# A change to a kernel

A Trainium2 kernel in raw Bass. Each change is traced through the code before it is run; then its result is given, and at the end why.

## The inputs

From the reference program:

~~~python
kernel_name = 'mk_gnn_preln_d2_gnn_r8_d3d61d'
~~~

The reference program's inputs, by name, type and shape:

~~~text
x: float32 [1250, 1024]
src: int32 [20000]
dst: int32 [20000]
edge_weight: float32 [20000]
L0_gnn_wenc: float32 [500, 1024]
L0_gnn_benc: float32 [500]
L0_gnn_wdec: float32 [1024, 500]
L0_gnn_bdec: float32 [1024]
L0_gnn_conv_weight: float32 [500, 500]
L0_gnn_lin_weight: float32 [500, 500]
L1_gnn_W: float32 [1024, 1024]
L1_gnn_b: float32 [1024]
~~~

## The kernel

This version passes the check below. Parts that the changes do not touch are left out, as marked.

~~~python
from contextlib import ExitStack
import concourse.bass as bass
from concourse import mybir
ALU = mybir.AluOpType
ACT = mybir.ActivationFunctionType
AX = mybir.AxisListType.X
F32 = mybir.dt.float32
F32R = mybir.dt.float32r
F16 = mybir.dt.float16
BF16 = mybir.dt.bfloat16
I32 = mybir.dt.int32
U32 = mybir.dt.uint32
NODES, D, F, EDGES = 1250, 1024, 500, 20000
P = 128
T = 10
KD = D // P
KF = 4
FP = KF * P
B = 2 * P
NB = 5
S = 500
NS = 3
W = 25
NW = NODES // W
WS = S // W
WC = W * T
SUB = 5
SD = W // SUB
KC = SD * T
ROWS = NODES // SD
EP = 125
RG = ROWS // EP
ALIGN = 16
ROW = 128
HC = EDGES // ALIGN // EP
CH = EDGES // EP
RING = 3
UNITS = 4
STG = 4
XBANKS = 6
LATE = 2
XRING = 6
WPARTS = 3
LAG = 2
SIGS = 4
FIRST = 6
AHEAD = 2
OPEN = 4.0
PAIR = 2
HSCALE = 1024.0
MAGIC = 12582912.0
EPS = 1e-5
KEY, SLO, W1, W2, W3 = range(5)
NODESP = P * T
HK = KD // 2
LEFTS = 4
ZCOLS = 2 * P * NB
PRODUCTS = (
# ... lines 59 to 66 left out
NP = len(PRODUCTS)
FINAL = {out: p for p, (_, _, out) in enumerate(PRODUCTS)}
CHAIN = {p: max([q for q in range(p) if PRODUCTS[q][1] == PRODUCTS[p][1]], default=None) for p in range(NP)}
LEFT_SUMS = {2: ((0, 0), (1, 0), (0, 0)), 4: ((0, 1), (0, 1), (0, 0)), 5: ((0, 0), (1, 1), (0, 0))}
RIGHTS = (
# ... lines 72 to 79 left out
NK = len(RIGHTS) - 2
RIGHT_AT = ((1, 2), (1, 13), (13, 14), (24, 24), (None, 25), (None, 34), (None, 36))
TRADES = ((0, 2), (1, None), (2, 3), (None, 4), (3, None), (4, 5), (None, 6))
def tile_rows(t):
    return min(P, NODES - P * t)
def feat_rows(f):
    return min(P, F - P * f)
def block_cols(b):
    return min(B, NODES - B * b)
def agg_cols(n):
    return min(S, NODES - S * n)
def schedule():
    def turn(b):
        return [("t", b, q) for q in range(KD // 2)]
    def statistics(b):
        return [("stats", 2 * b), ("stats", 2 * b + 1), ("var", 2 * b, 2 * b + 2), ("scale", 2 * b, 2 * b + 2)]
    def norms(b):
        return [("norm", 2 * b), ("norm", 2 * b + 1)]
    def encoder(b):
        return [("e", b, f) for f in range(KF)]
    def mix(*lists):
        return [s for _, _, s in sorted(((j + 0.5) / len(l), i, s) for i, l in enumerate(lists) for j, s in enumerate(l))]
# ... lines 102 to 107 left out
    steps = statistics(0)[:3] + [("starts",), ("idents",)] + statistics(0)[3:] + norms(0) + statistics(1)[:3] + cut_we[:1]
# ... lines 109 to 123 left out
    def due(w):
        return w + OPEN * (NW - w) / NW
# ... lines 126 to 140 left out
            if len(late) > LAG:
                steps += [("lo", *late.pop(0))]
        if s[0] != "end":
            steps += [s]
            if i >= begin:
                spent += s[0] in ("e", "g", "swl")
        if s[0] in ("e", "g", "t", "edges"):
            late += [s]
        if len(late) > LAG:
            steps += [("lo", *late.pop(0))]
    steps += [("lo", *g) for g in late]
    steps += [("general",)]
    for n in range(NS):
        if n:
            steps += [("swl", n, f) for f in range(KF)]
        units = [("unit", n, k) for k in range(T)]
        steps += units[:AHEAD] + (opening[2:] if n == 0 else [])
        for k in range(T):
            steps += units[k + AHEAD:k + AHEAD + 1]
            steps += [("sk", n, k)]
            if n == 0:
                steps += [("degree", k)] + ([("flip", k)] if k < T - 2 else [])
            if (n, k) == (1, 0):
                steps += [("degrees",), ("flip", T - 2), ("flip", T - 1), ("load", "wd")]
            if n == NS - 1 and k % 2 == 0 and k // 2 < KF:
                steps += [("cut", "wd", k // 2)]
        if n + 1 < NS:
            steps += [("raw", n + 1)]
        steps += [("s", n)]
    for t in range(T):
        steps += [("p", t), ("stats1", t), ("roots1", t), ("norm1", t)]
        if t:
            steps += [("h1lo", t - 1)]
    steps += [("h1lo", T - 1), ("load", "w1")]
    steps += [("layer1",), ("bias",)]
    shares = [("share", t) for t in range(T)]
    products = [(p, b) for p in range(NP) for b in range(NB)]
    for b in range(NB):
        for f in range(KD):
            steps += [("z", b, f)]
# ... lines 181 to 193 left out
    steps += [("trade",)]
    for i, (p, b) in enumerate(products):
        steps += [("sum", *s) for s in products[i + LEFTS:i + LEFTS + 1] if s[0] in LEFT_SUMS]
        steps += [("left", *s) for s in products[i + LEFTS - 1:i + LEFTS]]
        steps += [("o", p, b)]
        if b == NB - 1 and p + 2 < NP:
            steps += [("fetch", p + 2)]
    return steps
def build(nc, x, edge_rows, heads_dst, nat_src, nat_dst, nat_w,
          wenc, benc, wdec, wconv, wlin, w1, b1, out):
    adj = nc.dram_tensor("adj_scratch", (P, NW, WC), F32).ap()
    rest = nc.dram_tensor("rest_scratch", (P, T, NODES), F16).ap()
    kept = nc.dram_tensor("right_scratch", (NK, P, 2, HK, D // 2), F32).ap()
    STEPS = schedule()
    banks_of, before_in_bank, accs, frees, his, last, turns = {}, {}, {}, {}, {}, {}, {}
    def bank_for(g, first, n):
        i = turns.get((first, n), 0)
        turns[first, n] = i + 1
        banks_of[g] = first + i % n
        before_in_bank[g] = last.get(banks_of[g])
        last[banks_of[g]] = g
    dense = (0, XBANKS)
    for s in STEPS:
        if s[0] == "p":
            dense = (0, 8)
        if s[0] == "swl":
            bank_for(("s", s[1], s[2]), *dense)
        elif s[0] in ("t", "e", "g", "z", "bias", "edges"):
            bank_for(s, *dense)
        elif s[0] == "o":
            if CHAIN[s[1]] is None:
                bank_for(s, *dense)
            else:
                banks_of[s] = banks_of["o", CHAIN[s[1]], s[2]]
                last[banks_of[s]] = s
        elif s[0] == "p":
            for i in range(2):
                bank_for((*s, i), *dense)
        if s[0] in ("t", "e", "g", "z", "bias", "s", "p", "o", "edges"):
            parts = {"s": KF, "p": 2}.get(s[0])
            for g in [s] if parts is None else [(*s, i) for i in range(parts)]:
                accs[g] = len(accs)
                if s[0] != "z":
                    frees[g] = len(frees)
                if s[0] in ("t", "g", "s"):
                    his[g] = len(his)
    nth = {(p, b): p * NB + b for p in range(NP) for b in range(NB)}
    sums = {s: i + 1 for i, s in enumerate([s for s in STEPS if s[0] in ("fold", "sum")])}
    mixes = {s[1:]: i + 1 for i, s in enumerate([s for s in STEPS if s[0] == "mix"])}
    made = {p: i for i, (p, _, _) in enumerate(RIGHTS)}
    cuts = {s: i for i, s in enumerate([s for s in STEPS if s[0] == "cut"])}
    with ExitStack() as ctx:
        base = (nc.sbuf_base + 31) // 32 * 32
        def at(name, shape, dt, off):
            n = 1
            for s in shape[1:]:
                n *= s
            assert base + off + n * (2 if dt in (F16, BF16) else 4) <= nc.sbuf_usable_end, name
            return nc.alloc_sbuf_tensor_at(name, shape, dt, offset=base + off)
        def sem(name):
            return ctx.enter_context(nc.semaphore(name))
        top = [0]
        def small(name, shape, dt):
            n = 1
            for s in shape[1:]:
                n *= s
            off = top[0]
            top[0] += (n * (2 if dt in (F16, BF16) else 4) + 31) // 32 * 32
            return at(name, shape, dt, off)
        kkey = small("kkey", [128, ROWS, 2], BF16)
        skey = small("skey", [128, ROWS, 2], BF16)
        wq = small("wq", [128, ROWS, WPARTS, 2], BF16)
        iota_s = small("iota_s", [128, 128], BF16)
        a2_rest = at("a2_rest", [P, T, B], F16, 0)
        assert top[0] >= T * B * 2
        iota_k = small("iota_k", [128, WC], BF16)
        ident = small("ident", [128, 128], F32)
        ident16 = small("ident16", [128, 128], F16)
        identb = small("identb", [128, 128], BF16)
        lane = small("lane", [128, 128], F32)
        pcol = small("pcol", [128, 1], F32)
        ones = small("ones", [128, 2], F32)
        ones16 = small("ones16", [128, 1], F16)
        benc_c = small("benc_c", [P, KF], F32)
        stats = small("stats", [P, 2, 2, 6], F32)
        mv = small("mv", [P, T, 2], F32)
        std = small("std", [P, T], F32)
# ... lines 281 to 283 left out
        dsq = small("dsq", [P, T], F32)
        dis = small("dis", [P, T], F32)
        dis_s = small("dis_s", [P, T], F32)
        dis_u = small("dis_u", [P, T], F32)
        dis16 = small("dis16", [P, T, 2], F16)
        csum = small("csum", [P, T], F32)
        cb = small("cb", [P, T], F32)
# ... lines 291 to 296 left out
        missed = small("missed", [1, 1], I32)
        dacc = small("dacc", [P, WC], F32)
        R_HT = (top[0] + 31) // 32 * 32
        R_C = R_HT + 40000
        R_H0T = R_HT + 4 * KD * ZCOLS + 4 * 8192 + 1024
        R_STG = R_H0T + 32768
        R_RAW = R_STG + 4000 + SIGS * B * 4
        R_G = R_RAW + 20000
        R_OX = R_G + 40960
        R_X = R_OX + (RING * SUB * (256 + 8 * KC) + 31) // 32 * 32
        R_END = R_X + 4 * 4096
        assert R_C + 32768 <= R_H0T and base + R_END <= nc.sbuf_usable_end, (base + R_END, nc.sbuf_usable_end)
        hT = [at(f"hT{i}", [P, KF, NODES], F32R, R_HT + 20000 * i) for i in range(2)]
        cnt = at("cnt", [P, T, NODESP], F16, R_C)
# ... lines 311 to 317 left out
        edges = at("edges", [EP, RG, 3, ROW], I32, R_RAW)
# ... lines 319 to 322 left out
        firsts = at("firsts", [EP, ROWS], F16, R_RAW + 11008)
        before = at("before", [EP, HC, ROWS], F16, R_C)
        wc = [at(f"wc{i}", [P, KF, F], F32R, R_X + 8000 * i) for i in range(2)]
        g_ = [at(f"g{i}", [P, T, F], F32R, R_G + 20000 * i) for i in range(2)]
        wl = [at(f"wl{i}", [P, KF, F], F32R, R_H0T + 8000 * i) for i in range(2)]
        units = [at(f"unit{i}", [P, UNITS, S], F32R, R_H0T + 16384 + 8000 * i) for i in range(2)]
        gen_i = [at(f"gen_i{i}", [EP, CH], I32, R_H0T + 16384 + 640 * i) for i in range(2)]
        gen = [at(f"gen{i}", [EP, CH], F32, R_H0T + 16384 + 640 * (2 + i)) for i in range(13)]
        gen16 = at("gen16", [EP, CH], BF16, R_H0T + 16384 + 640 * 15)
        gen_src = [at(f"gen_src{i}", [EP, 128], BF16, R_OX + 256 * i) for i in range(1 + WPARTS)]
        gen_key = at("gen_key", [EP, WC], BF16, R_OX + 1024)
        rest16 = [at(f"rest16_{i}", [P, WC], F16, R_STG + 2016 + 512 * i) for i in range(2)]
        raw = at("raw", [P, WS, T, W], F32, R_RAW)
        a2 = at("a2", [P, T, NODESP], F16, R_OX)
        st = hT
        wd = [at("wd_hi", [P, KF, D], F32R, R_C + 16384), at("wd_lo", [P, KF, D], F32R, R_C)]
        x1_at = [4096 * i for i in range(4)] + [R_RAW - R_H0T + 3616 + 4096 * i for i in range(4)] + [R_RAW - R_H0T - 480, 16384]
        x1 = [at(f"x1_{t}", [P, D], F32, R_H0T + o) for t, o in enumerate(x1_at)]
        relu1 = at("relu1", [P, 2, D], F32, R_H0T + 20480)
        b1_bc = at("b1_bc", [P, D], F32, R_H0T + 29696)
        bt = at("bt", [P, D], F32, R_H0T + 33792)
        assert R_H0T + 58368 <= R_G
        h1 = [at("h1_hi", [P, T, D], F16, R_G), at("h1_lo", [P, T, D], F16, R_G + 20480)]
        zs = at("zs", [P, KD, ZCOLS], F32, R_HT)
        right_at = R_HT + 4 * KD * ZCOLS
# ... lines 348 to 360 left out
        bank = [ctx.enter_context(nc.psum_tensor(f"bank{i}", [128, 512], F32)) for i in range(8)]
# ... lines 362 to 390 left out
        loops_in = sem("loops_in")
        flipped = sem("flipped")
# ... lines 393 to 405 left out
        dis_ready = sem("dis_ready")
        acc_ready = sem("acc_ready")
        hi_ready = sem("hi_ready")
        bank_free = sem("bank_free")
# ... lines 410 to 418 left out
        deg_sums = sem("deg_sums")
        dsq_ready = sem("dsq_ready")
        rstd_ready = sem("rstd_ready")
        relu_ready = sem("relu_ready")
        wl_used = sem("wl_used")
        unit_hi = sem("unit_hi")
        unit_ready = sem("unit_ready")
        unit_used = sem("unit_used")
        h1_hi_ready = sem("h1_hi_ready")
        h1_ready = sem("h1_ready")
        cb_ready = sem("cb_ready")
        bt_ready = sem("bt_ready")
        xo_ready = sem("xo_ready")
        rest_in = sem("rest_in")
        rest_used = sem("rest_used")
        rest_again = sem("rest_again")
        gen_rest = sem("gen_rest")
        gen_in = sem("gen_in")
        gen_fields = sem("gen_fields")
        gen_pair = sem("gen_pair")
        gen_used = sem("gen_used")
        gen_stage = sem("gen_stage")
        gen_out = sem("gen_out")
        gen_deg = sem("gen_deg")
        block = ctx.enter_context(nc.Block())
        def acc_done(eng, g):
            eng.wait_ge(acc_ready, accs[g] + 1)
        def hi_done(eng, g):
            eng.wait_ge(hi_ready, his[g] + 1)
        def read_done(eng, g):
            if g[0] == "z":
                eng.wait_ge(zs_ready, KD * g[1] + g[2] + 1)
            else:
                eng.wait_ge(bank_free, frees[g] + 1)
        def cut_done(eng, name, k):
            eng.wait_ge(cut_ready[name], k + 1)
        def cut_lo(eng, ops, s):
            raw_w, parts = cut_of[s[1]]
            eng.wait_ge(cut_hi, cuts[s] + 1)
            ops.tensor_tensor(parts[1][:, s[2], :], raw_w[:, s[2], :], parts[0][:, s[2], :].bitcast(F32),
                              ALU.subtract).then_inc(cut_ready[s[1]], 1)
        def loaded(eng, name, k):
            eng.wait_ge(we_in[k * 2 // KD] if name == "we" else cut_in[name], 16)
        def side(b, place):
            t, h = place
            return zs[:, HK * h:HK * (h + 1), P * (2 * b + t):P * (2 * b + t + 1)]
        def slot_of(i):
            return (i + 1) % 2
        def left_free(eng, p, b):
            i = nth[p, b] - LEFTS
            if i >= 0:
                acc_done(eng, ("o", i // NB, i % NB))
        @block.sync
        def _(sp):
            def rows(a, t):
                return a[P * t:P * t + tile_rows(t), :]
            def load_raw(n, done):
                sp.dma_start(raw[:, 0:agg_cols(n) // W, :, :].rearrange("p w s d -> p w (s d)"),
                             adj[:, WS * n:WS * n + agg_cols(n) // W, :]).then_inc(done, 16)
            sp.dma_start(heads_i[:], heads_dst).then_inc(heads_in, 16)
            for t in range(XRING):
                sp.dma_start(h0[t][0:tile_rows(t), :], rows(x, t)).then_inc(x_in[t], 16)
                if t == 3:
                    for i in range(2):
# ... lines 483 to 485 left out
            for s in STEPS:
# ... lines 487 to 490 left out
                elif s[0] == "general":
                    for i in range(STG):
                        sp.wait_ge(stage_out[i], 16 * len(range(i, NW, STG)))
                    sp.wait_ge(missed_ready, 1)
                    m = sp.value_load(missed[0:1, 0:1], min_val=0, max_val=1)
# ... lines 496 to 504 left out
                elif s[0] == "t" and s[2] == KD // 2 - 1:
                    acc_done(sp, s)
                    for t in range(2 * s[1] + XRING, min(2 * s[1] + XRING + 2, T)):
                        sp.dma_start(h0[t % XRING][0:tile_rows(t), :], rows(x, t)).then_inc(x_in[t], 16)
                elif s == ("load", "wc"):
                    acc_done(sp, ("t", NB - 1, KD // 2 - 1))
# ... lines 511 to 515 left out
                    def fourth(h):
                        return w1[512 * h[0]:512 * (h[0] + 1), 512 * h[1]:512 * (h[1] + 1)].rearrange("(k p) f -> p k f", p=P)
                    def bring(i):
                        _, first, minus = RIGHTS[i]
                        sp.dma_start(whole[slot_of(i)][:], fourth(first)).then_inc(w1_in[i], 16)
                        if minus and minus != "before":
                            sp.dma_start(second[slot_of(i)][:], fourth(minus)).then_inc(w1_in[i], 16)
# ... lines 523 to 533 left out
                elif s[0] == "fetch":
                    p = s[1]
                    acc_done(sp, ("o", p - 2, NB - 1))
                    sp.dma_start(both[p % 2][:].bitcast(F32), kept[made[p]]).then_inc(kept_in[p], 16)
                elif s[0] == "raw":
                    n = s[1]
                    if n:
                        sp.wait_ge(unit_ready, T * n)
                    else:
                        for i in range(STG):
                            sp.wait_ge(stage_out[i], 16 * len(range(i, WS, STG)))
                    load_raw(n, raw_in[n])
                elif s[0] == "flip":
                    k = s[1]
                    if k == 0:
                        sp.wait_ge(stage_ready, NW)
                        acc_done(sp, ("g", T - 1))
                        sp.wait_ge(blank, 1)
                    sp.wait_ge(loops_in, k + 1)
                    sp.dma_start(a2[:, :, P * k:P * (k + 1)], cnt[:, k, :], transpose=True).then_inc(flipped, 16)
                elif s == ("load", "wd"):
                    sp.wait_ge(deg_sums, 1)
                    sp.wait_ge(flipped, 16 * T)
                    sp.dma_start(cut_of["wd"][0][:], wdec.rearrange("(k p) f -> p k f", p=P)).then_inc(cut_in["wd"], 16)
                elif s == ("s", NS - 1):
                    sp.wait_ge(wl_used, NS)
                    for t in range(T):
                        if t == 4:
                            sp.wait_ge(unit_ready, T * NS)
                        if t == T - 1:
                            acc_done(sp, ("s", NS - 1, KF - 1))
                        sp.dma_start(x1[t][0:tile_rows(t), :], rows(x, t)).then_inc(xb_in[t], 16)
                    sp.dma_start(b1_bc[:], b1.broadcast_to([P, D])).then_inc(b1_in, 16)
                elif s[0] == "layer1":
                    read_done(sp, ("p", T - 1, 1))
                    m = sp.value_load(missed[0:1, 0:1], min_val=0, max_val=1)
                    with sp.If(m != 0):
                        for b in range(NB):
                            if b:
                                sp.wait_ge(rest_used, b)
                            sp.dma_start(a2_rest[:, :, 0:block_cols(b)], rest[:, :, B * b:B * b + block_cols(b)]).then_inc(rest_in, 16)
                            sp.wait_ge(rest_in, 16 * (b + 1))
                    sp.wait_ge(stage_ready, NW)
                elif s[0] == "o":
                    p, b = s[1:]
                    t, i = PRODUCTS[p][2]
                    if FINAL[t, i] == p:
                        half = slice(512 * i, 512 * (i + 1))
                        read_done(sp, s)
                        sp.dma_start(rows(out, 2 * b + t)[:, half], x1[2 * b + t][0:tile_rows(2 * b + t), half]).then_inc(out_done, 16)
            sp.wait_ge(out_done, 16 * 2 * T)
        @block.gpsimd
        def _(pool):
            def iota(o, pattern, first, step):
                nc.gpsimd.iota(o, pattern, base=first, channel_multiplier=step,
                               allow_small_or_imprecise_dtypes=True).then_inc(iotas, 1)
            iota(lane[:], [[1, 128]], 0, 0)
            iota(pcol[:], [[0, 1]], 0, 1)
# ... lines 592 to 599 left out
            nc.gpsimd.memset(minus_half[:], -0.5).then_inc(iotas, 1)
            pool.wait_ge(iotas, 11)
            nc.gpsimd.memset(hT[0][96:128, KF - 1, :].bitcast(F32), 1.0).then_inc(bias_rows, 1)
            nc.gpsimd.memset(hT[1][96:128, KF - 1, :].bitcast(F32), 0.0).then_inc(bias_rows, 1)
            pool.wait_ge(bias_rows, 2)
            for s in STEPS:
                if s[0] == "starts":
                    pool.wait_ge(starts_ready, 1)
                    for j in range(RG):
                        nc.gpsimd.indirect_dma_start(edges[:, j, :, :].rearrange("p f e -> p (f e)"), None, edge_rows,
                                                     bass.IndirectOffsetOnAxis(ap=start[:, j:j + 1], axis=0)).then_inc(rows_in, 16)
                    nc.gpsimd.memset(cnt[:, :, NODES:NODESP], 0.0).then_inc(blank, 1)
                elif s[0] == "var":
                    t0, t1 = s[1:]
                    pool.wait_ge(var_ready, t0 // 2 + 1)
                    nc.gpsimd.tensor_tensor(std[:, t0:t1], dis[:, t0:t1], minus_half[:, 0:t1 - t0], ALU.pow).then_inc(power_ready, 1)
                elif s[0] == "general":
                    pool.wait_ge(missed_ready, 1)
                    m = pool.value_load(missed[0:1, 0:1], min_val=0, max_val=1)
                    with pool.If(m != 0):
                        pool.wait_ge(stage_ready, NW)
                        nc.gpsimd.memset(dacc[:], 0.0).then_inc(gen_deg, 1)
                        with pool.Fori(0, NW) as w:
                            pool.wait_ge(gen_deg, w + 1)
                            pool.wait_ge(gen_stage, 3 * w + 3)
                            nc.gpsimd.tensor_tensor(dacc[:], dacc[:], stage[:, 1, :], ALU.add).then_inc(gen_deg, 1)
                        pool.wait_ge(gen_deg, NW + 1)
                    pool.wait_ge(stage_ready, NW)
                elif s == ("load", "w1"):
                    acc_done(pool, ("p", T - 1, 1))
                    nc.gpsimd.memset(zs[:, :, NODES:ZCOLS], 0.0).then_inc(pad_ready, 1)
                elif s[0] == "z" and s[2] == 0:
                    b = s[1]
                    m = pool.value_load(missed[0:1, 0:1], min_val=0, max_val=1)
                    with pool.If(m != 0):
                        acc_done(pool, ("z", b - 1, KD - 1) if b else ("bias",))
                        nc.gpsimd.dma_start(a2_rest[:, :, 0:block_cols(b)], rest[:, :, B * b:B * b + block_cols(b)]).then_inc(rest_again, 16)
                        pool.wait_ge(rest_again, 16 * (b + 1))
                    pool.wait_ge(stage_ready, NW)
                elif s[0] == "share":
                    t = s[1]
                    n = tile_rows(t)
                    pool.wait_ge(bt_ready, t + 1)
                    pool.wait_ge(h1_ready, T)
                    nc.gpsimd.tensor_tensor(x1[t][0:n, :], x1[t][0:n, :], bt[0:n, :], ALU.add).then_inc(xo_ready, 1)
        @block.scalar
        def _(act):
            act.wait_ge(iotas, 11)
            nc.scalar.activation(csum[:, 0:1], epsc[:], ACT.Sigmoid)
            for s in STEPS:
# ... lines 650 to 655 left out
                elif s[0] == "roots1":
                    t = s[1]
                    n = tile_rows(t)
                    act.wait_ge(mv_ready, T + t + 1)
                    nc.scalar.activation(std[0:n, t:t + 1], mv[0:n, t:t + 1, 1], ACT.Sqrt, bias=epsc[0:n, :]).then_inc(std_ready, 1)
                elif s[0] == "degrees":
                    act.wait_ge(deg_sums, 1)
                    nc.scalar.activation(dsq[:], deg[:], ACT.Sqrt).then_inc(dsq_ready, 1)
                elif s[0] == "cut":
                    raw_w, parts = cut_of[s[1]]
                    loaded(act, s[1], s[2])
                    nc.scalar.copy(parts[0][:, s[2], :], raw_w[:, s[2], :]).then_inc(cut_hi, 1)
                elif s[0] == "t":
                    b, q = s[1:]
# ... lines 670 to 673 left out
                    nc.scalar.copy(h0T[b % 2][0][:, 2 * q:2 * q + 2, 0:n],
                                   bank[banks_of[s]][:, 0:2 * B].rearrange("p (k n) -> p k n", k=2)[:, :, 0:n]).then_inc(hi_ready, 1)
                elif s[0] == "e":
                    b, f = s[1:]
# ... lines 678 to 686 left out
                    nc.scalar.activation(sig[0:m, i, 0:n], bank[banks_of[s]][0:m, 0:n], ACT.Sigmoid,
                                         bias=benc_c[0:m, f:f + 1]).then_inc(sig_ready, 1)
                elif s[0] == "g":
                    t = s[1]
                    n = tile_rows(t)
                    acc_done(act, s)
                    nc.scalar.copy(g_[0][0:n, t, :], bank[banks_of[s]][0:n, 0:F]).then_inc(hi_ready, 1)
                elif s[0] == "parts":
                    act.wait_ge(rows_in, 16 * RG)
# ... lines 696 to 698 left out
                    nc.scalar.copy(df, edges[:, :, 1, :])
                    nc.scalar.copy(sf, edges[:, :, 0, :]).then_inc(parts_ready, 1)
                elif s[0] == "edges":
                    act.wait_ge(cap_acc, 1)
# ... lines 703 to 705 left out
                elif s[0] == "win":
                    w = s[1]
                    act.wait_ge(pair_used, w + 1)
                    o = wbank[w % 2][:, 0:2 * WC].rearrange("p (i c s d) -> p c i s d", i=SUB, c=2, s=T)
                    nc.scalar.copy(cnt[:, :, W * w:W * w + W].rearrange("p s (i d) -> p i s d", i=SUB), o[:, 0]).then_inc(cnt_ready, 1)
                    if w >= STG:
                        act.wait_ge(stage_out[w % STG], 16 * (w // STG))
                    nc.scalar.copy(stage[:, w % STG, :].rearrange("p (s i d) -> p i s d", s=T, i=SUB), o[:, 1]).then_inc(stage_ready, 1)
                elif s[0] == "general":
                    act.wait_ge(missed_ready, 1)
                    m = act.value_load(missed[0:1, 0:1], min_val=0, max_val=1)
                    with act.If(m != 0):
                        for i in range(STG):
                            act.wait_ge(stage_out[i], 16 * len(range(i, NW, STG)))
                        act.wait_ge(stage_ready, NW)
                        with act.Fori(0, NW) as w:
# ... lines 722 to 798 left out
        def _(dve):
            chain = [0]
            v = nc.vector
            def link(ins):
                chain[0] += 1
                ins.then_inc(vec, 1)
                dve.wait_ge(vec, chain[0])
            def divide(o, tmp, a, n):
                link(v.tensor_scalar(tmp, a, 1.0 / n, -(n - 1) / (2.0 * n), ALU.mult, ALU.add))
                link(v.tensor_scalar(o, tmp, MAGIC, MAGIC, ALU.add, ALU.subtract))
            def statistics(t, src, n, rows):
                for i in range(2):
                    if n > 1 and i == 0:
                        dve.wait_ge(mv_ready, n - 1)
                    ins = v.bn_stats(stats[0:rows, t % 2, i, :], src[:, 512 * i:512 * (i + 1)])
                link(ins)
                v.bn_aggr(mv[0:rows, t, :], stats[0:rows, t % 2, :, :].rearrange("p a b -> p (a b)")).then_inc(mv_ready, 1)
            def norm1(t):
                n = tile_rows(t)
                dve.wait_ge(mv_ready, T + t + 1)
                dve.wait_ge(std_ready, t + 1)
                r, m = rstd[0:n, t:t + 1], nbias[0:n, t:t + 1]
                link(v.reciprocal(r, std[0:n, t:t + 1]))
                link(v.tensor_tensor(r, r, dis_s[0:n, t:t + 1], ALU.mult))
                v.scalar_tensor_tensor(m, mv[0:n, t, 0:1], -1.0, r, ALU.mult, ALU.mult).then_inc(rstd_ready, 1)
# ... lines 824 to 831 left out
            for s in STEPS:
# ... lines 833 to 920 left out
                elif s[0] == "general":
                    dve.wait_ge(missed_ready, 1)
                    m = dve.value_load(missed[0:1, 0:1], min_val=0, max_val=1)
                    with dve.If(m != 0):
# ... lines 925 to 927 left out
                        def glink(ins):
                            n[0] += 1
                            ins.then_inc(gen_fields, 1)
                            dve.wait_ge(gen_fields, n[0])
# ... lines 932 to 945 left out
                        def keyed(m_, rel, hi_, width):
                            v.tensor_scalar(a, rel, 0.0, None, ALU.is_ge).then_inc(gen_fields, 1)
                            dve.wait_ge(gen_fields, m_ + 1)
                            v.scalar_tensor_tensor(a, rel, float(width), a, ALU.is_lt, ALU.mult).then_inc(gen_fields, 1)
                            dve.wait_ge(gen_fields, m_ + 2)
                            v.scalar_tensor_tensor(d_, hi_, float(width), rel, ALU.mult, ALU.add).then_inc(gen_fields, 1)
                            dve.wait_ge(gen_fields, m_ + 3)
                            v.scalar_tensor_tensor(key, d_, 1.0, a, ALU.add, ALU.mult).then_inc(gen_fields, 1)
# ... lines 954 to 968 left out
                        n1 = n0 + 5 * NW
                        v.tensor_scalar(a, df, 1.0 / P, -(P - 1) / (2.0 * P), ALU.mult, ALU.add).then_inc(gen_fields, 1)
                        dve.wait_ge(gen_fields, n1 + 1)
                        v.tensor_scalar(shi, a, MAGIC, MAGIC, ALU.add, ALU.subtract).then_inc(gen_fields, 1)
                        dve.wait_ge(gen_fields, n1 + 2)
                        v.scalar_tensor_tensor(slo, shi, -float(P), df, ALU.mult, ALU.add).then_inc(gen_fields, 1)
                        dve.wait_ge(gen_fields, n1 + 3)
                        v.tensor_scalar(c_, sf, 0.0, None, ALU.add).then_inc(gen_fields, 1)
# ... lines 977 to 1003 left out
                elif s[0] == "s":
                    n = s[1]
                    c = agg_cols(n)
                    for f in range(KF):
# ... lines 1008 to 1010 left out
                        v.tensor_tensor(st[1][0:m, f, S * n:S * n + c], bank[banks_of[g]][0:m, 0:c],
                                        st[0][0:m, f, S * n:S * n + c].bitcast(F32), ALU.subtract).then_inc(bank_free, 1)
                elif s[0] == "degree":
                    k = s[1]
                    dve.wait_ge(cnt_ready, NW)
                    v.tensor_reduce(deg[:, k:k + 1], cnt[:, k, 0:NODES], AX, ALU.add).then_inc(deg_parts, 1)
                    n = tile_rows(k)
                    dve.wait_ge(deg_parts, k + 1)
                    v.tensor_tensor(cnt[:, k, P * k:P * k + n], cnt[:, k, P * k:P * k + n], ident16[:, 0:n], ALU.add).then_inc(loops_in, 1)
                elif s[0] == "degrees":
                    m = dve.value_load(missed[0:1, 0:1], min_val=0, max_val=1)
                    with dve.If(m != 0):
                        dve.wait_ge(gen_deg, NW + 1)
                        v.tensor_reduce(deg[:], dacc[:].rearrange("p (s d) -> p s d", d=W), AX, ALU.add).then_inc(gen_deg, 1)
                        dve.wait_ge(gen_deg, NW + 2)
                    dve.wait_ge(deg_parts, T)
                    v.tensor_scalar(deg[:], deg[:], 1.0, None, ALU.add).then_inc(deg_sums, 1)
                    dve.wait_ge(dsq_ready, 1)
                    link(v.reciprocal(dis[:], dsq[:]))
                    v.tensor_scalar(dis_u[:], dis[:], 1.0 / HSCALE, None, ALU.mult)
                    link(v.tensor_scalar(dis_s[:], dis[:], HSCALE, None, ALU.mult))
                    link(v.tensor_copy(dis16[:, :, 0], dis_s[:]))
                    v.tensor_tensor(dis16[:, :, 1], dis_s[:], dis16[:, :, 0], ALU.subtract).then_inc(dis_ready, 1)
                    dve.wait_ge(dis_ready, 1)
                elif s[0] == "p":
                    t = s[1]
                    n = tile_rows(t)
                    dve.wait_ge(xb_in[t], 16)
                    for i in range(2):
                        g = ("p", t, i)
                        half = slice(512 * i, 512 * (i + 1))
                        acc_done(dve, g)
                        v.tensor_tensor(x1[t][0:n, half], bank[banks_of[g]][0:n, :], x1[t][0:n, half], ALU.add).then_inc(bank_free, 1)
                elif s[0] == "stats1":
                    t = s[1]
                    read_done(dve, ("p", t, 1))
                    statistics(t, x1[t][0:tile_rows(t), :], T + t, tile_rows(t))
                elif s[0] == "norm1":
                    norm1(s[1])
                elif s[0] == "h1lo":
                    t = s[1]
                    n = tile_rows(t)
                    dve.wait_ge(relu_ready, T + t + 1)
                    dve.wait_ge(h1_hi_ready, t + 1)
                    v.tensor_tensor(h1[1][0:n, t, :], relu1[0:n, t % 2, :], h1[0][0:n, t, :], ALU.subtract).then_inc(h1_ready, 1)
                elif s[0] == "bias":
                    acc_done(dve, s)
                    pc = bank[banks_of[s]][:, 0:2 * T].rearrange("p (t i) -> p t i", i=2)
                    v.tensor_reduce(csum[:], pc, AX, ALU.add).then_inc(bank_free, 1)
                    read_done(dve, s)
                    v.tensor_tensor(cb[:], csum[:], dis_u[:], ALU.mult).then_inc(cb_ready, 1)
                elif s[0] == "fold":
                    b = s[1]
                    dve.wait_ge(zs_ready, KD * (b + 1))
                    if b == NB - 1:
                        dve.wait_ge(pad_ready, 1)
                    v.tensor_tensor(side(b, (1, 0)), side(b, (1, 0)), side(b, (1, 1)), ALU.add).then_inc(summed, 1)
                elif s[0] == "sum":
                    p, b = s[1:]
                    place, one, other = LEFT_SUMS[p]
                    dve.wait_ge(summed, sums[s] - 1)
                    v.tensor_tensor(side(b, place), side(b, one), side(b, other), ALU.subtract).then_inc(summed, 1)
                elif s[0] == "mix":
# ... lines 1074 to 1098 left out
                elif s[0] == "o":
# ... lines 1100 to 1107 left out
                    xs = x1[t][0:n, 512 * i:512 * (i + 1)]
                    v.scalar_tensor_tensor(xs, bank[banks_of[s]][0:n, :], dis_u[0:n, t:t + 1], xs, ALU.mult, ALU.add).then_inc(bank_free, 1)
        @block.tensor
        def _(pe):
            def take(g):
                if before_in_bank[g] is not None:
                    read_done(pe, before_in_bank[g])
                elif banks_of[g] >= XBANKS:
                    pe.wait_ge(stage_ready, NW)
                return bank[banks_of[g]]
            def product(o, lhs, rhs, first, last):
                pe.matmul(o, lhs[0], rhs[0], start=first, stop=False, skip_group_check=True)
                pe.matmul(o, lhs[0], rhs[1], start=False, stop=False, skip_group_check=True)
                return pe.matmul(o, lhs[1], rhs[0], start=False, stop=last, skip_group_check=True)
            def layer1_z(o, b, f, tiles, parts):
                c = block_cols(b)
                for k in tiles:
                    n = tile_rows(k)
                    pe.wait_ge(h1_ready, k + 1)
                    pe.wait_ge(flipped, 16 * T)
                    for part in parts:
                        if part:
                            pe.wait_ge(rest_again, 16 * (b + 1))
                        moving = a2_rest[0:n, k, 0:c] if part else a2[0:n, k, B * b:B * b + c]
                        for i in range(2):
                            ins = pe.matmul(o, h1[i][0:n, k, 128 * f:128 * (f + 1)], moving,
                                            start=(k == 0 and part == 0 and i == 0),
                                            stop=(k == T - 1 and part == parts[-1] and i == 1),
                                            skip_group_check=True)
                return ins
            def layer1(parts):
                for s in STEPS[STEPS.index(("layer1",)) + 1:]:
                    if s[0] == "bias":
                        o = take(s)
                        pe.wait_ge(dis_ready, 1)
                        pe.wait_ge(flipped, 16 * T)
                        for k in range(T):
                            n = tile_rows(k)
                            for t in range(T):
                                ins = pe.matmul(o[0:tile_rows(t), 2 * t:2 * t + 2], a2[0:n, k, P * t:P * t + tile_rows(t)],
                                                dis16[0:n, k, :], start=(k == 0 and t == 0), stop=(k == T - 1 and len(parts) == 1),
                                                skip_group_check=True)
                        if len(parts) > 1:
                            for b in range(NB):
                                pe.wait_ge(rest_in, 16 * (b + 1))
                                for k in range(T):
                                    n = tile_rows(k)
                                    for t in range(2 * b, 2 * b + 2):
                                        ins = pe.matmul(o[0:tile_rows(t), 2 * t:2 * t + 2],
                                                        a2_rest[0:n, k, P * (t - 2 * b):P * (t - 2 * b) + tile_rows(t)],
                                                        dis16[0:n, k, :], start=False, stop=(k == T - 1), skip_group_check=True)
                                if b < NB - 1:
                                    ins.then_inc(rest_used, 1)
                        ins.then_inc(acc_ready, 1)
                    elif s[0] == "z":
                        b, f = s[1:]
                        c = block_cols(b)
                        if b == 0 and f < FIRST:
                            if f == 0:
                                banks = []
                                for i in range(FIRST):
                                    banks += [take(("z", 0, i))]
                                    layer1_z(banks[i][:, 0:c], 0, i, range(T - LATE), parts)
                            ins = layer1_z(banks[f][:, 0:c], 0, f, range(T - LATE, T), parts)
                        else:
                            ins = layer1_z(take(s)[:, 0:c], b, f, range(T), parts)
                        ins.then_inc(acc_ready, 1)
                    elif s[0] == "o":
                        p, b = s[1:]
                        slot = nth[p, b] % LEFTS
                        if CHAIN[p] is None:
                            o = take(s)
                        else:
                            o = bank[banks_of[s]]
                            read_done(pe, ("o", CHAIN[p], b))
                        pe.wait_ge(left_ready, nth[p, b] + 1)
                        if p < 2:
                            pe.wait_ge(right_ready, HK * (made[p] + 1))
                        else:
                            pe.wait_ge(kept_in[p], 16)
                        for k in range(HK):
                            ins = product(o[:], [left[j][:, slot, k, :] for j in range(2)], [right[p % 2][j][:, k, :] for j in range(2)],
                                          CHAIN[p] is None and k == 0, k == HK - 1)
                        ins.then_inc(acc_ready, 1)
            pe.wait_ge(iotas, 11)
            pe.wait_ge(before_ready, 1)
# ... lines 1194 to 1198 left out
            for s in STEPS:
                if s[0] == "edges":
                    pe.wait_ge(fields_ready, 1)
                    for i, (o, c) in enumerate(((wbank[0], 0), (wbank[0], ROWS), (wbank[1], 0), (wbank[1], ROWS), (take(s), 0))):
# ... lines 1203 to 1205 left out
                        if i == 3:
                            ins.then_inc(fields_turned, 1)
                    ins.then_inc(acc_ready, 1)
                    pe.matmul(wbank[0][0:1, 2 * ROWS:2 * ROWS + 1], cap[:], ones[0:EP, 0:1], start=False, stop=True,
                              skip_group_check=True).then_inc(cap_acc, 1)
                elif s[0] == "win":
                    w = s[1]
# ... lines 1213 to 1224 left out
                elif s[0] == "t":
# ... lines 1226 to 1229 left out
                    for g, j in ahead + rest_of:
# ... lines 1231 to 1234 left out
                        for i in range(2):
                            k = 2 * g + i
                            ins = pe.transpose(into[:, B * i + P * j:B * i + P * j + n], h0[t % XRING][0:n, 128 * k:128 * (k + 1)],
                                               ident[0:n, 0:n])
                    ins.then_inc(acc_ready, 1)
                elif s[0] == "e":
                    b, f = s[1:]
# ... lines 1242 to 1246 left out
                    for k in range(KD if group else 0):
                        read_done(pe, ("t", b, k // 2))
                        cut_done(pe, "we", k)
                        for o, g in zip(os, group):
                            ins = product(o, [we[i][:, k, P * g:P * g + feat_rows(g)] for i in range(2)],
                                          [h0T[b % 2][i][:, k, 0:block_cols(b)] for i in range(2)], k == 0, k == KD - 1)
                            if k == KD - 1:
                                ins.then_inc(acc_ready, 1)
                elif s[0] == "g":
                    t = s[1]
# ... lines 1257 to 1269 left out
                        def pair(k, first):
                            pe.wait_ge(gen_pair, k + 1)
                            key, o = gen_key[:], wbank[0]
                            pe.matmul(o[:, 0:WC], gen_src[0][:], key, start=first, stop=False, skip_group_check=True)
                            for part in gen_src[1:]:
                                ins = pe.matmul(o[:, WC:2 * WC], part[:], key, start=False, stop=False, skip_group_check=True)
                            ins.then_inc(gen_used, 1)
                        def counted(k, first):
                            pe.wait_ge(gen_pair, k + NW * CH + 1)
                            pe.matmul(wbank[0][:, 0:WC], gen_src[0][:], gen_key[:], start=first, stop=False,
                                      skip_group_check=True).then_inc(gen_used, 1)
# ... lines 1281 to 1338 left out
def kernel(**inputs):
# ... lines 1340 to 1343 left out
    def rows(v, pad):
        v = np.concatenate([v, np.full(ROW + ALIGN, pad, v.dtype)]).view(np.int32)
        return np.lib.stride_tricks.sliding_window_view(v, ROW)[0:EDGES + ALIGN:ALIGN]
    def natural(v):
        return np.ascontiguousarray(v.reshape(EP, CH))
    def padded(v):
        return np.ascontiguousarray(np.concatenate([v, np.zeros((FP - len(v), *v.shape[1:]), v.dtype)]))
# ... lines 1351 to 1362 left out
    args = [nc.dram_tensor(n, v.shape, mybir.dt.from_np(v.dtype), kind="ExternalInput").ap() for n, v in arrays.items()]
    out = nc.dram_tensor("out", (NODES, D), F32, kind="ExternalOutput").ap()
# ... lines 1365 to 1368 left out
~~~

## The check

Each version is built for the chip and then run in the instruction-level simulator with its race detector on. The run must end, and the outputs must be finite and agree with the reference within bounds. A version can fail by a data race, a semaphore race, a deadlock, NaN or inf, wrong values, a read of memory that it has not written, or a refusal by the build. The simulator fills memory that was never written with NaN and refuses most reads of bytes that still belong to an earlier tile.

## Change 1, to the kernel above

~~~diff
--- before.py
+++ after.py
@@ -150,6 +150,7 @@
             steps += [("lo", *late.pop(0))]
     steps += [("lo", *g) for g in late]
     steps += [("general",)]
+    sums = list(range(T))
     for n in range(NS):
         if n:
             steps += [("swl", n, f) for f in range(KF)]
@@ -161,7 +162,9 @@
             if n == 0:
                 steps += [("degree", k)] + ([("flip", k)] if k < T - 2 else [])
             if (n, k) == (1, 0):
-                steps += [("degrees",), ("flip", T - 2), ("flip", T - 1), ("load", "wd")]
+                steps += [("degrees",), ("row",), ("flip", T - 2), ("flip", T - 1), ("load", "wd")]
+            if n == 1 and k > 2:
+                steps += [("rowsum", sums.pop(0)) for _ in range(2 - k % 2)]
             if n == NS - 1 and k % 2 == 0 and k // 2 < KF:
                 steps += [("cut", "wd", k // 2)]
         if n + 1 < NS:
@@ -203,6 +206,7 @@
           wenc, benc, wdec, wconv, wlin, w1, b1, out):
     adj = nc.dram_tensor("adj_scratch", (P, NW, WC), F32).ap()
     rest = nc.dram_tensor("rest_scratch", (P, T, NODES), F16).ap()
+    row = nc.dram_tensor("row_scratch", (T, P), F32).ap()
     kept = nc.dram_tensor("right_scratch", (NK, P, 2, HK, D // 2), F32).ap()
     STEPS = schedule()
     banks_of, before_in_bank, accs, frees, his, last, turns = {}, {}, {}, {}, {}, {}, {}
@@ -218,7 +222,7 @@
             dense = (0, 8)
         if s[0] == "swl":
             bank_for(("s", s[1], s[2]), *dense)
-        elif s[0] in ("t", "e", "g", "z", "bias", "edges"):
+        elif s[0] in ("t", "e", "g", "z", "edges"):
             bank_for(s, *dense)
         elif s[0] == "o":
             if CHAIN[s[1]] is None:
@@ -229,7 +233,7 @@
         elif s[0] == "p":
             for i in range(2):
                 bank_for((*s, i), *dense)
-        if s[0] in ("t", "e", "g", "z", "bias", "s", "p", "o", "edges"):
+        if s[0] in ("t", "e", "g", "z", "s", "p", "o", "edges"):
             parts = {"s": KF, "p": 2}.get(s[0])
             for g in [s] if parts is None else [(*s, i) for i in range(parts)]:
                 accs[g] = len(accs)
@@ -265,6 +269,7 @@
         wq = small("wq", [128, ROWS, WPARTS, 2], BF16)
         iota_s = small("iota_s", [128, 128], BF16)
         a2_rest = at("a2_rest", [P, T, B], F16, 0)
+        dis_row = at("dis_row", [P, NODESP], F32, 0)
         assert top[0] >= T * B * 2
         iota_k = small("iota_k", [128, WC], BF16)
         ident = small("ident", [128, 128], F32)
@@ -332,6 +337,7 @@
         gen_src = [at(f"gen_src{i}", [EP, 128], BF16, R_OX + 256 * i) for i in range(1 + WPARTS)]
         gen_key = at("gen_key", [EP, WC], BF16, R_OX + 1024)
         rest16 = [at(f"rest16_{i}", [P, WC], F16, R_STG + 2016 + 512 * i) for i in range(2)]
+        weighted = at("weighted", [P, NODES], F16, R_STG)
         raw = at("raw", [P, WS, T, W], F32, R_RAW)
         a2 = at("a2", [P, T, NODESP], F16, R_OX)
         st = hT
@@ -429,6 +435,11 @@
         cb_ready = sem("cb_ready")
         bt_ready = sem("bt_ready")
         xo_ready = sem("xo_ready")
+        row_out = sem("row_out")
+        row_in = sem("row_in")
+        rows_summed = sem("rows_summed")
+        rest_sums = sem("rest_sums")
+        rest_summed = sem("rest_summed")
         rest_in = sem("rest_in")
         rest_used = sem("rest_used")
         rest_again = sem("rest_again")
@@ -543,6 +554,12 @@
                         for i in range(STG):
                             sp.wait_ge(stage_out[i], 16 * len(range(i, WS, STG)))
                     load_raw(n, raw_in[n])
+                elif s[0] == "row":
+                    sp.wait_ge(dis_ready, 1)
+                    with nc.allow_non_contiguous_dma("single words"):
+                        sp.dma_start(row.rearrange("t p -> p t"), dis[:]).then_inc(row_out, 16)
+                    sp.wait_ge(row_out, 16)
+                    sp.dma_start(dis_row[:], row.rearrange("t p -> (t p)").unsqueeze(0).broadcast_to([P, NODESP])).then_inc(row_in, 16)
                 elif s[0] == "flip":
                     k = s[1]
                     if k == 0:
@@ -563,9 +580,11 @@
                         if t == T - 1:
                             acc_done(sp, ("s", NS - 1, KF - 1))
                         sp.dma_start(x1[t][0:tile_rows(t), :], rows(x, t)).then_inc(xb_in[t], 16)
+                    sp.wait_ge(rows_summed, T)
                     sp.dma_start(b1_bc[:], b1.broadcast_to([P, D])).then_inc(b1_in, 16)
                 elif s[0] == "layer1":
                     read_done(sp, ("p", T - 1, 1))
+                    sp.wait_ge(rows_summed, T)
                     m = sp.value_load(missed[0:1, 0:1], min_val=0, max_val=1)
                     with sp.If(m != 0):
                         for b in range(NB):
@@ -632,7 +651,8 @@
                     b = s[1]
                     m = pool.value_load(missed[0:1, 0:1], min_val=0, max_val=1)
                     with pool.If(m != 0):
-                        acc_done(pool, ("z", b - 1, KD - 1) if b else ("bias",))
+                        acc_done(pool, ("z", b - 1, KD - 1) if b else ("p", T - 1, 1))
+                        pool.wait_ge(rest_sums, 1)
                         nc.gpsimd.dma_start(a2_rest[:, :, 0:block_cols(b)], rest[:, :, B * b:B * b + block_cols(b)]).then_inc(rest_again, 16)
                         pool.wait_ge(rest_again, 16 * (b + 1))
                     pool.wait_ge(stage_ready, NW)
@@ -1053,12 +1073,23 @@
                     dve.wait_ge(relu_ready, T + t + 1)
                     dve.wait_ge(h1_hi_ready, t + 1)
                     v.tensor_tensor(h1[1][0:n, t, :], relu1[0:n, t % 2, :], h1[0][0:n, t, :], ALU.subtract).then_inc(h1_ready, 1)
+                elif s[0] == "rowsum":
+                    k = s[1]
+                    dve.wait_ge(row_in, 16)
+                    dve.wait_ge(loops_in, k + 1)
+                    v.scalar_tensor_tensor(weighted[:], cnt[:, k, 0:NODES], 1.0, dis_row[:, 0:NODES], ALU.mult, ALU.mult,
+                                           accum_out=csum[:, k:k + 1]).then_inc(rows_summed, 1)
                 elif s[0] == "bias":
-                    acc_done(dve, s)
-                    pc = bank[banks_of[s]][:, 0:2 * T].rearrange("p (t i) -> p t i", i=2)
-                    v.tensor_reduce(csum[:], pc, AX, ALU.add).then_inc(bank_free, 1)
-                    read_done(dve, s)
-                    v.tensor_tensor(cb[:], csum[:], dis_u[:], ALU.mult).then_inc(cb_ready, 1)
+                    dve.wait_ge(rows_summed, T)
+                    m = dve.value_load(missed[0:1, 0:1], min_val=0, max_val=1)
+                    with dve.If(m != 0):
+                        dve.wait_ge(rest_sums, 1)
+                        pc = bank[0][:, 0:2 * T].rearrange("p (t i) -> p t i", i=2)
+                        v.tensor_reduce(dsq[:], pc, AX, ALU.add).then_inc(rest_summed, 1)
+                        dve.wait_ge(rest_summed, 1)
+                        v.scalar_tensor_tensor(csum[:], dsq[:], 1.0 / HSCALE, csum[:], ALU.mult, ALU.add).then_inc(rest_summed, 1)
+                        dve.wait_ge(rest_summed, 2)
+                    v.tensor_tensor(cb[:], csum[:], dis[:], ALU.mult).then_inc(cb_ready, 1)
                 elif s[0] == "fold":
                     b = s[1]
                     dve.wait_ge(zs_ready, KD * (b + 1))
@@ -1138,16 +1169,10 @@
             def layer1(parts):
                 for s in STEPS[STEPS.index(("layer1",)) + 1:]:
                     if s[0] == "bias":
-                        o = take(s)
-                        pe.wait_ge(dis_ready, 1)
-                        pe.wait_ge(flipped, 16 * T)
-                        for k in range(T):
-                            n = tile_rows(k)
-                            for t in range(T):
-                                ins = pe.matmul(o[0:tile_rows(t), 2 * t:2 * t + 2], a2[0:n, k, P * t:P * t + tile_rows(t)],
-                                                dis16[0:n, k, :], start=(k == 0 and t == 0), stop=(k == T - 1 and len(parts) == 1),
-                                                skip_group_check=True)
                         if len(parts) > 1:
+                            o = bank[0]
+                            read_done(pe, ("p", T - 1, 1))
+                            pe.wait_ge(dis_ready, 1)
                             for b in range(NB):
                                 pe.wait_ge(rest_in, 16 * (b + 1))
                                 for k in range(T):
@@ -1155,10 +1180,10 @@
                                     for t in range(2 * b, 2 * b + 2):
                                         ins = pe.matmul(o[0:tile_rows(t), 2 * t:2 * t + 2],
                                                         a2_rest[0:n, k, P * (t - 2 * b):P * (t - 2 * b) + tile_rows(t)],
-                                                        dis16[0:n, k, :], start=False, stop=(k == T - 1), skip_group_check=True)
-                                if b < NB - 1:
-                                    ins.then_inc(rest_used, 1)
-                        ins.then_inc(acc_ready, 1)
+                                                        dis16[0:n, k, :], start=(b == 0 and k == 0 and t == 0), stop=(k == T - 1),
+                                                        skip_group_check=True)
+                                ins.then_inc(rest_used if b < NB - 1 else rest_sums, 1)
+                            pe.wait_ge(cb_ready, 1)
                     elif s[0] == "z":
                         b, f = s[1:]
                         c = block_cols(b)
~~~

### Trace

1. Hunks in order.
- Schedule: a list of ten sums; a "row" step after "degrees"; "rowsum" steps at n = 1, k > 2.
- DRAM `row` (T, P).
- "bias" leaves the bank and `accs` lists (two hunks).
- `dis_row` at offset 0, 5120 bytes per partition; `weighted` at R_STG, 2500 bytes.
- Five semaphores.
- SP: "row" stores and reloads `dis`; `rows_summed` waits before `b1_bc` and in "layer1".
- Pool: the first rest reload waits on "p" and `rest_sums`.
- DVE: "rowsum" reads `cnt` and `dis_row`, writes `weighted` and `csum`; "bias" is rewritten.
- PE: the bias matmuls over `a2` go; the rest product stays, in bank 0.

2. Count of rowsums. `2 - k % 2` gives k=3: 1, k=4: 2, 5: 1, 6: 2, 7: 1, 8: 2, 9: 1, a total of 10. Index order is 0 at k=3; 1, 2 at k=4; 3 at 5; 4, 5 at 6; 6 at 7; 7, 8 at 8; 9 at 9. `rows_summed` reaches T.

3. Values. The old product used `a2`, the transpose of `cnt[:, k, :]`, so o[p, t] was the sum of cnt[p, t, c] times scaled dis[c]. The new sum over `cnt[:, k, 0:NODES]` times `dis_row` is the same with unscaled dis. `row.rearrange("t p -> p t")` puts dis[p, t] at 128t + p, the column order of `cnt`. The self-loops are in, by `wait_ge(loops_in, k + 1)`. `cb` now multiplies by `dis`, not `dis_u`, which matches the lost HSCALE. In the rest branch the sum is divided by HSCALE. The values agree. An fp16 `weighted` costs at most a small rounding.

4. Does `dis_row` fit over dead data? kkey and skey take 1024 each (250*2*2 = 1000 rounded up), wq 3008, iota_s 256: 5312 bytes, so 5120 stays inside them. SP waits `dis_ready`, which DVE gives after `cnt_ready` NW, hence after the windows on PE and ACT. Later, `a2_rest` loads wait for `rows_summed` T in "layer1", and Pool's wait `rest_sums`, which depends on those loads. These orders are closed by printed lines.

5. `weighted`, R_STG to +2500, lies over `stage` (declaration left out). SP at "general" waits for all `stage_out`, then later issues "row"; DVE waits `row_in` 16. `b1_bc` starts at R_H0T+29696 and ends at 33792, over the first 1024 bytes of R_STG; the added SP wait on `rows_summed` covers it. `bt` begins at 33792 and overlaps too, but its use follows the b1 load.

6. Can SP and DVE block each other? "row" waits `dis_ready`, needing `dsq_ready` from ACT, needing `deg_sums`; none of these needs the last two flips. The first rowsum waits `row_in`, which SP issues after flips 0 to 7, whose `loops_in` comes from n = 0. The final flips only come later. There is no cycle.

7. PSUM and PE. Every printed "bias" accumulation wait is gone with its `accs` entry. In the rest branch `read_done(pe, ("p", T - 1, 1))` frees bank 0, the first matmul has start=True, and `pe.wait_ge(cb_ready, 1)` keeps z out while DVE reads it. With no missed edge neither happens.

8. `cnt` has a new late reader. Who overwrites it? `cnt` is at R_C, 2560 bytes per k, ending at R_C+25600. `wd_hi` is at R_C+16384, 4096 bytes per chunk. Chunk 0 covers 16384 to 20480, which is the end of cnt k=6 (15360 to 17920) and all of k=7 (17920 to 20480). Chunk 1 covers k=8 and part of k=9; chunk 2 the end of k=9.

9. The writer is ACT: `loaded(act, ...)`, then `nc.scalar.copy(parts[0][:, s[2], :], ...)`, at n = 2, k = 0, 2, 4. `loaded` waits `cut_in["wd"]`, whose DMA waits only `deg_sums` and `flipped` 16*T. Those covered the old readers of `cnt`: the reduces, the loop adds and the flips. The rowsums come later and hold nothing back. ACT has no `rows_summed` wait in the diff.

10. Is there an indirect order? ACT's earlier unit steps are in left-out lines, so only their likely waits can be followed. SP's raw(2) load waits `unit_ready` 20. Unit (1, 9) is emitted at k=7, before `("rowsum", 6)`. If `unit_ready` comes at the unit step, it says nothing of rowsums 6 to 9. ACT's step ("s", 1) needs the accumulation of sk(1, 9), which needs the same units. Reuse of four unit slots by unit (2, 2) asks at least for sk(1, 8), which is emitted before rowsums 7 to 9.

11. Chunk 1 at k=2 is better off. Unit (2, 4) reuses the slot of (2, 0), so ACT would hear of sk(2, 0) on PE, after swl(2, f). Two of the banks of ("s", 2, f) were last used by ("s", 1, 0) and ("s", 1, 1), whose `bank_free` DVE gives after rowsum 9. Chunks 1 and 2 seem ordered this way; for chunk 0 no printed line shows an order. The doubt is whether ACT could write it while DVE reads cnt k=6 or 7.

12. DVE's own `wd_lo` writes at R_C follow the rowsums and wait `cut_hi`, so they add little.

13. Neighbours on DVE: rowsums 1 and 2 both write all of `weighted` with no wait between. Nothing reads it, and the Trainium skill's Vector page warns about read-after-write without a semaphore; it does not say that two writes swap. Elsewhere this kernel waits even for a read before a write (`deg_parts`), so a detector may object. That is a second, weaker suspicion of the same kind.

14. Operands: fp16, fp32 and fp16 output in SBUF on DVE, start partition 0 for all; `accum_out` is fp32 [P, 1]. The single-word DMA moves 1280 words, far under the descriptor limit of the DMA page. Both are legal.

15. Weighing. The arithmetic, waits and space close. The open fault is ACT's first `wd_hi` chunk over cnt k=6 and 7, read by rowsums 6 and 7, with the old guard `flipped` no longer naming the last reader. The left-out unit lines could supply an order, but no printed line does. The forecast is a data race.

Verdict before the run: it fails with a data race (chance of passing: 34 in 100).

### Result

The version failed with a data race.

~~~text
RaceCondition: Single-core race (core 0)
READ(cnt_87) without proper synchronization with prior op WRITE(wd_raw_178) that updates wd_in to 16, but this READ only waited on wd_in >= 0. The prior op is SDMA packets on HWDGE queue of SP (qSPDynamicHW) engines 0,1,2,3,4,5,6,7,8,9,10,11,12,13,14,15 (#80 on engine 0).
Prior Instruction I-367 :  SP DMACopy wait:S[flipped]>=160 out=[dt.float32@wd_raw_178_set:[[4096, 128], [1024, 4], [1, 1024]]] in=[dt.float32@wdec_set:[[1024, 128], [131072, 4], [1, 1024]]] queue=qSPDynamicHW mode=Copy oob_is_err=True cce_op=AluOpType.bypass single_packet=False ant_dge_precooked=True  update:S[wd_in]+=16
Current Instruction I-2495 : DVE TensorScalarPtr wait:S[loops_in]>=1 out=[dt.float16@weighted_146_set:[[1250, 128], [1, 1250]], dt.float32@csum_75_set:[[10, 128], [1, 1]]] in=[dt.float16@cnt_87_set:[[12800, 128], [1, 1250]], 1, dt.float32@dis_row_54_set:[[1280, 128], [1, 1250]]] op0=AluOpType.mult reverse0=False op1=AluOpType.mult reverse1=False apply_transpose=False is_tensor_scalar_addr=False is_scalar_tensor_tensor=True is_tensor_tensor_scan=False negate_second_output=False  update:S[rows_summed]++1
~~~

## Trying a fix

The message sets DVE's I-2495, which reads `cnt` from its first element with `loops_in` at least 1 and so is rowsum 0, against SP's I-367, the load of `wdec` into `wd_raw`. That load waits for `flipped` 160 and `deg_sums`. They covered the old readers of `cnt`, but the change puts `("rowsum", 0)` at (1, 3), after `("load", "wd")` at (1, 0), with no wait between. Step 9 saw this weak guard but blamed ACT's copy; `wd_raw`, whose declaration is left out, likely starts at R_C. The load has to wait for `rows_summed` T. Placed on SP, this also orders ACT's `wd_hi` copies, through `cut_in`. Step 13's unwaited rewriting of `weighted` is the same kind of omission, and is mended by waiting for the previous rowsum.

~~~diff
--- before.py
+++ after.py
@@ -571,4 +571,5 @@
                 elif s == ("load", "wd"):
                     sp.wait_ge(deg_sums, 1)
+                    sp.wait_ge(rows_summed, T)
                     sp.wait_ge(flipped, 16 * T)
                     sp.dma_start(cut_of["wd"][0][:], wdec.rearrange("(k p) f -> p k f", p=P)).then_inc(cut_in["wd"], 16)
@@ -1077,4 +1078,6 @@
                     k = s[1]
                     dve.wait_ge(row_in, 16)
+                    if k:
+                        dve.wait_ge(rows_summed, k)
                     dve.wait_ge(loops_in, k + 1)
                     v.scalar_tensor_tensor(weighted[:], cnt[:, k, 0:NODES], 1.0, dis_row[:, 0:NODES], ALU.mult, ALU.mult,
~~~

All ten reads of `cnt` now end before the load overwrites it, and ACT's cuts follow the load. The new risk is a deadlock, since SP stops at (1, 0) until the rowsum at (1, 9). The printed steps show SP's next load, `("raw", 2)`, only after that, and `row` with both last flips before it, so no cycle appears. Sums run in index order, so count k is reachable. The overlays `dis_row` and `weighted` remain the likeliest hidden fault. Chance of passing: 77 in 100.

The patched version passed the check.

The pass bears out the missing order: `sp.wait_ge(rows_summed, T)` cures the fault, though the patched version was not run on a chip. The overlap of the `wd` load with the rowsums is given up, and SP stands at (1, 0) until the tenth sum. The wait on `weighted` was not tested alone, so its need is not proven. That `wd_raw` starts at R_C was a guess at a left-out line. If it does, its 16384 bytes per partition end inside the part of `cnt` for k = 6, so seven sums would be enough for the load itself; the wait for all ten also orders ACT's copies over k = 6 to 9.

## Why change 1 failed

A DMA that overwrites a buffer must be ordered after every read of the old bytes; the message reports a pair without that order. The DMA page adds that DMA engines do not wait on semaphores, so SP has to wait before issuing. Before the change `deg_sums` and `flipped` counted every `cnt` reader that mattered here. On a chip the sums could be taken over weight bytes, if the load lands first (not run).

The trace in hindsight. The forecast was right, but the blamed pair was not the reported one. Step 9 decided it: it saw that the `wd` load waits only for `deg_sums` and `flipped`, and that rowsums hold nothing back, yet ignored where that DMA writes.
Step 9, "The writer is ACT": the reported writer is SP's DMA. Step 15, "The open fault is ACT's first `wd_hi` chunk over cnt k=6 and 7": the reported read is k = 0. Its "waits and space close" is false as well: the bytes of `wd_raw` were never checked, and the load's waits do not cover the rowsums.
Steps 10 and 11 rested on left-out unit lines. The message does not settle the ACT overlap; the patched version orders it through the load. Step 13's `weighted` doubt also stays open here; the patched version adds `dve.wait_ge(rows_summed, k)`, which was not tested alone.

To carry over. When a change adds a later reader of a buffer whose bytes are reused, check every writer into that space, first the DMA that loads the new data, and ask whether it is ordered after the new reader, by its own wait or through a chain of waits.
